# TensorE filler matmuls and matmul order around the layer-0 gate, the layer-0 FFN and the layer-1 norm transposes

A Trainium2 kernel in raw Bass, reviewed for correctness before it was run.

## The reference

~~~python
import numpy as np
import jax
import jax.numpy as jnp
def _softmax(x, axis=-1):
    return jax.nn.softmax(x, axis=axis)
def _gelu(x):
    return jax.nn.gelu(x, approximate=True)
def _silu(x):
    return jax.nn.silu(x)
def _sigmoid(x):
    return jax.nn.sigmoid(x)
def _layernorm(x, axis=-1, eps=1e-05):
    m = jnp.mean(x, axis=axis, keepdims=True)
    v = jnp.var(x, axis=axis, keepdims=True)
    return (x - m) / jnp.sqrt(v + eps)
def _scatter_add(tgt, idx, src, axis=0):
    return tgt.at[idx].add(src)
def _segment_sum(src, seg, n):
    return jax.ops.segment_sum(src, seg, n)
kernel_name = 'mk_seq_preln_d2_jaxref_r8_ee3305'
def setup_inputs(seed: int=0):
    np.random.seed(seed)
    _w = jnp.asarray
    def _L0_attn_setup():
        import jax, jax.numpy as jnp
        import numpy as np
        import math
        D_MODEL, N_HEADS, D_K, D_C, D_HR = (128, 8, 128, 32, 32)
        B, S = (4, 256)
        key = jax.random.key(seed)
        ks = jax.random.split(key, 17)
        def lin(k, fan_in, fan_out):
            lim = 1.0 / math.sqrt(fan_in)
            kw, kb = jax.random.split(k)
            W = jax.random.uniform(kw, (fan_in, fan_out), jnp.float32, -lim, lim)
            b = jax.random.uniform(kb, (fan_out,), jnp.float32, -lim, lim)
            return (W, b)
        W_DQ, b_DQ = lin(ks[0], D_MODEL, D_C)
        W_UQ, b_UQ = lin(ks[1], D_C, N_HEADS * D_K)
        W_DKV, b_DKV = lin(ks[2], D_MODEL, D_C)
        W_UK, b_UK = lin(ks[3], D_C, N_HEADS * D_K)
        W_UV, b_UV = lin(ks[4], D_C, N_HEADS * D_K)
        W_QR, b_QR = lin(ks[5], D_C, N_HEADS * D_HR)
        W_KR, b_KR = lin(ks[6], D_MODEL, D_HR)
        W_O, b_O = lin(ks[7], N_HEADS * D_K, D_MODEL)
        h_t = jax.random.normal(ks[8], (B, S, D_MODEL), jnp.float32)
        return {'h_t': h_t, 'W_DQ': W_DQ, 'b_DQ': b_DQ, 'W_UQ': W_UQ, 'b_UQ': b_UQ, 'W_DKV': W_DKV, 'b_DKV': b_DKV, 'W_UK': W_UK, 'b_UK': b_UK, 'W_UV': W_UV, 'b_UV': b_UV, 'W_QR': W_QR, 'b_QR': b_QR, 'W_KR': W_KR, 'b_KR': b_KR, 'W_O': W_O, 'b_O': b_O}
    _L0_attn_in = _L0_attn_setup()
    def _L0_ffn_setup():
        import jax, jax.numpy as jnp
        import numpy as np
        TOP_K = 2
        key = jax.random.key(seed)
        ks = jax.random.split(key, 6)
        B, S, D, BN, E = (32, 256, 128, 64, 8)
        return {'x': jax.random.normal(ks[0], (B, S, D), dtype=jnp.float32), 'gate_w': jax.random.normal(ks[1], (E, D), dtype=jnp.float32) * 0.02, 'down_w': jax.random.normal(ks[2], (E, BN, D), dtype=jnp.float32) * 0.02, 'down_b': jax.random.normal(ks[3], (E, BN), dtype=jnp.float32) * 0.02, 'up_w': jax.random.normal(ks[4], (E, D, BN), dtype=jnp.float32) * 0.02, 'up_b': jax.random.normal(ks[5], (E, D), dtype=jnp.float32) * 0.02}
    _L0_ffn_in = _L0_ffn_setup()
    def _L1_attn_setup():
        import jax, jax.numpy as jnp
        import numpy as np
        HEADS = 16
        DIM_HEAD = 64
        ANCHORS = 64
        DIM = 128
        INNER = HEADS * DIM_HEAD
        SCALE = DIM_HEAD ** (-0.5)
        key = jax.random.key(seed)
        ks = jax.random.split(key, 5)
        b, n = (8, 512)
        x = jax.random.normal(ks[0], (b, n, DIM), dtype=jnp.float32)
        W_emb = jax.random.normal(ks[1], (2 * INNER, DIM), dtype=jnp.float32) * DIM ** (-0.5)
        W_anchor = jax.random.normal(ks[2], (ANCHORS, DIM_HEAD), dtype=jnp.float32) * DIM_HEAD ** (-0.5)
        W_out = jax.random.normal(ks[3], (DIM, INNER), dtype=jnp.float32) * INNER ** (-0.5)
        b_out = jnp.zeros((DIM,), dtype=jnp.float32)
        return {'x': x, 'W_emb': W_emb, 'W_anchor': W_anchor, 'W_out': W_out, 'b_out': b_out}
    _L1_attn_in = _L1_attn_setup()
    def _L1_ffn_setup():
        import jax, jax.numpy as jnp
        import numpy as np
        B, S, D, M, E, K = (2, 256, 128, 176, 8, 2)
        key = jax.random.key(seed)
        k0, k1, k2, k3, k4 = jax.random.split(key, 5)
        scale = 0.02
        return {'x': jax.random.normal(k0, (B, S, D), dtype=jnp.float32), 'w_gate': jax.random.normal(k1, (D, E), dtype=jnp.float32) * scale, 'w_g': jax.random.normal(k2, (E, D, M), dtype=jnp.float32) * scale, 'w_u': jax.random.normal(k3, (E, D, M), dtype=jnp.float32) * scale, 'w_d': jax.random.normal(k4, (E, M, D), dtype=jnp.float32) * scale}
    _L1_ffn_in = _L1_ffn_setup()
    _d = {'L0_attn_h_t': _L0_attn_in['h_t'], 'L0_attn_W_DQ': _L0_attn_in['W_DQ'], 'L0_attn_b_DQ': _L0_attn_in['b_DQ'], 'L0_attn_W_UQ': _L0_attn_in['W_UQ'], 'L0_attn_b_UQ': _L0_attn_in['b_UQ'], 'L0_attn_W_DKV': _L0_attn_in['W_DKV'], 'L0_attn_b_DKV': _L0_attn_in['b_DKV'], 'L0_attn_W_UK': _L0_attn_in['W_UK'], 'L0_attn_b_UK': _L0_attn_in['b_UK'], 'L0_attn_W_UV': _L0_attn_in['W_UV'], 'L0_attn_b_UV': _L0_attn_in['b_UV'], 'L0_attn_W_QR': _L0_attn_in['W_QR'], 'L0_attn_b_QR': _L0_attn_in['b_QR'], 'L0_attn_W_KR': _L0_attn_in['W_KR'], 'L0_attn_b_KR': _L0_attn_in['b_KR'], 'L0_attn_W_O': _L0_attn_in['W_O'], 'L0_attn_b_O': _L0_attn_in['b_O'], 'L0_ffn_gate_w': _L0_ffn_in['gate_w'], 'L0_ffn_down_w': _L0_ffn_in['down_w'], 'L0_ffn_down_b': _L0_ffn_in['down_b'], 'L0_ffn_up_w': _L0_ffn_in['up_w'], 'L0_ffn_up_b': _L0_ffn_in['up_b'], 'L1_attn_W_emb': _L1_attn_in['W_emb'], 'L1_attn_W_anchor': _L1_attn_in['W_anchor'], 'L1_attn_W_out': _L1_attn_in['W_out'], 'L1_attn_b_out': _L1_attn_in['b_out'], 'L1_ffn_w_gate': _L1_ffn_in['w_gate'], 'L1_ffn_w_g': _L1_ffn_in['w_g'], 'L1_ffn_w_u': _L1_ffn_in['w_u'], 'L1_ffn_w_d': _L1_ffn_in['w_d']}
    _x0 = _d['L0_attn_h_t']
    _d['L0_attn_h_t'] = jax.random.normal(jax.random.fold_in(jax.random.key(seed), 1), (1, 2048, 128), dtype=_x0.dtype)
    del _x0
    return _d
def reference(L0_attn_h_t, L0_attn_W_DQ, L0_attn_b_DQ, L0_attn_W_UQ, L0_attn_b_UQ, L0_attn_W_DKV, L0_attn_b_DKV, L0_attn_W_UK, L0_attn_b_UK, L0_attn_W_UV, L0_attn_b_UV, L0_attn_W_QR, L0_attn_b_QR, L0_attn_W_KR, L0_attn_b_KR, L0_attn_W_O, L0_attn_b_O, L0_ffn_gate_w, L0_ffn_down_w, L0_ffn_down_b, L0_ffn_up_w, L0_ffn_up_b, L1_attn_W_emb, L1_attn_W_anchor, L1_attn_W_out, L1_attn_b_out, L1_ffn_w_gate, L1_ffn_w_g, L1_ffn_w_u, L1_ffn_w_d):
    def _L0_attn_ref(h_t, W_DQ, b_DQ, W_UQ, b_UQ, W_DKV, b_DKV, W_UK, b_UK, W_UV, b_UV, W_QR, b_QR, W_KR, b_KR, W_O, b_O):
        import jax, jax.numpy as jnp
        import numpy as np
        import math
        D_MODEL, N_HEADS, D_K, D_C, D_HR = (128, 8, 128, 32, 32)
        B, S = (4, 256)
        b, s, _ = h_t.shape
        c_q = h_t @ W_DQ + b_DQ
        c_kv = h_t @ W_DKV + b_DKV
        q_c = (c_q @ W_UQ + b_UQ).reshape(b, s, N_HEADS, D_K).transpose(0, 2, 1, 3)
        k_c = (c_kv @ W_UK + b_UK).reshape(b, s, N_HEADS, D_K).transpose(0, 2, 1, 3)
        v_c = (c_kv @ W_UV + b_UV).reshape(b, s, N_HEADS, D_K).transpose(0, 2, 1, 3)
        q_r = (c_q @ W_QR + b_QR).reshape(b, s, N_HEADS, D_HR).transpose(0, 2, 1, 3)
        k_r = (h_t @ W_KR + b_KR)[:, None, :, :]
        k_r = jnp.broadcast_to(k_r, (b, N_HEADS, s, D_HR))
        q = jnp.concatenate([q_c, q_r], axis=-1)
        k = jnp.concatenate([k_c, k_r], axis=-1)
        scale = 1.0 / math.sqrt(D_K + D_HR)
        scores = jnp.einsum('bhsd,bhtd->bhst', q, k) * scale
        attn = jax.nn.softmax(scores, axis=-1)
        o = jnp.einsum('bhst,bhtd->bhsd', attn, v_c)
        o = o.transpose(0, 2, 1, 3).reshape(b, s, N_HEADS * D_K)
        return o @ W_O + b_O
    def _L0_ffn_ref(x, gate_w, down_w, down_b, up_w, up_b):
        import jax, jax.numpy as jnp
        import numpy as np
        TOP_K = 2
        pooled = x.mean(axis=1)
        gate = jax.nn.softmax(pooled @ gate_w.T, axis=-1)
        top_w, top_i = jax.lax.top_k(gate, TOP_K)
        top_w = top_w / (top_w.sum(axis=-1, keepdims=True) + 1e-08)
        Wd = down_w[top_i]
        bd = down_b[top_i]
        Wu = up_w[top_i]
        bu = up_b[top_i]
        h = jax.nn.gelu(jnp.einsum('bsd,bkcd->bksc', x, Wd) + bd[:, :, None, :], approximate=False)
        h = h * top_w[:, :, None, None]
        out = jnp.einsum('bksc,bkdc->bsd', h, Wu)
        out = out + (top_w[:, :, None] * bu).sum(axis=1)[:, None, :]
        return out
    def _L1_attn_ref(x, W_emb, W_anchor, W_out, b_out):
        import jax, jax.numpy as jnp
        import numpy as np
        HEADS = 16
        DIM_HEAD = 64
        ANCHORS = 64
        DIM = 128
        INNER = HEADS * DIM_HEAD
        SCALE = DIM_HEAD ** (-0.5)
        b, n, _ = x.shape
        emb = x @ W_emb.T
        qk, v = jnp.split(emb, 2, axis=-1)
        qk = qk.reshape(b, n, HEADS, DIM_HEAD).transpose(0, 2, 1, 3)
        v = v.reshape(b, n, HEADS, DIM_HEAD).transpose(0, 2, 1, 3)
        anchor_B = qk @ W_anchor.T * SCALE
        attn = jax.nn.softmax(anchor_B, axis=-1)
        s = jnp.sum(attn, axis=-2)
        recip = s ** (-1.0)
        recip = jnp.where(jnp.isinf(recip), 0.0, recip)
        out = jnp.einsum('bhna,bhnd->bhad', attn, v)
        out = recip[..., None] * out
        out = jnp.einsum('bhna,bhad->bhnd', attn, out)
        out = out.transpose(0, 2, 1, 3).reshape(b, n, INNER)
        return out @ W_out.T + b_out
    def _L1_ffn_ref(x, w_gate, w_g, w_u, w_d):
        import jax, jax.numpy as jnp
        import numpy as np
        B, S, D, M, E, K = (2, 256, 128, 176, 8, 2)
        scores = x @ w_gate
        topk_scores, topk_idx = jax.lax.top_k(scores, K)
        topk_probs = jax.nn.softmax(topk_scores, axis=-1)
        gating = jnp.sum(jax.nn.one_hot(topk_idx, E, dtype=topk_probs.dtype) * topk_probs[..., None], axis=-2)
        hidden = jax.nn.silu(jnp.einsum('bsd,edm->ebsm', x, w_g)) * jnp.einsum('bsd,edm->ebsm', x, w_u)
        expert_out = jnp.einsum('ebsm,emd->ebsd', hidden, w_d)
        y = jnp.einsum('bse,ebsd->bsd', gating, expert_out)
        return y
    x = L0_attn_h_t
    x = x + _L0_attn_ref(_layernorm(x, axis=-1), L0_attn_W_DQ, L0_attn_b_DQ, L0_attn_W_UQ, L0_attn_b_UQ, L0_attn_W_DKV, L0_attn_b_DKV, L0_attn_W_UK, L0_attn_b_UK, L0_attn_W_UV, L0_attn_b_UV, L0_attn_W_QR, L0_attn_b_QR, L0_attn_W_KR, L0_attn_b_KR, L0_attn_W_O, L0_attn_b_O)
    x = x + _L0_ffn_ref(_layernorm(x, axis=-1), L0_ffn_gate_w, L0_ffn_down_w, L0_ffn_down_b, L0_ffn_up_w, L0_ffn_up_b)
    x = x + _L1_attn_ref(_layernorm(x, axis=-1), L1_attn_W_emb, L1_attn_W_anchor, L1_attn_W_out, L1_attn_b_out)
    x = x + _L1_ffn_ref(_layernorm(x, axis=-1), L1_ffn_w_gate, L1_ffn_w_g, L1_ffn_w_u, L1_ffn_w_d)
    return x
_drawn_inputs = setup_inputs
def setup_inputs(seed=0):
    import zlib
    import numpy as np
    out = dict(_drawn_inputs(seed))
    spreads = {'L1_attn_b_out': (0.0, 0.1)}
    factors = {'L0_attn_W_DQ': 8.0,
     'L0_attn_b_DQ': 8.0,
     'L0_attn_W_UQ': 8.0,
     'L0_attn_b_UQ': 8.0,
     'L0_attn_W_DKV': 8.0,
     'L0_attn_b_DKV': 2.761,
     'L0_attn_W_UK': 8.0,
     'L0_attn_b_UK': 8.0,
     'L0_attn_W_QR': 8.0,
     'L0_attn_b_QR': 8.0,
     'L0_attn_W_KR': 8.0,
     'L0_attn_b_KR': 8.0,
     'L0_ffn_gate_w': 2.871,
     'L0_ffn_down_w': 4.33,
     'L0_ffn_down_b': 8.0,
     'L0_ffn_up_w': 4.204,
     'L0_ffn_up_b': 2.973,
     'L1_attn_W_anchor': 8.0,
     'L1_ffn_w_gate': 8.0,
     'L1_ffn_w_g': 8.0,
     'L1_ffn_w_u': 8.0,
     'L1_ffn_w_d': 8.0}
    for name, (base, spread) in spreads.items():
        noise = np.random.default_rng([zlib.crc32(name.encode()), seed]).standard_normal(out[name].shape)
        drawn = base * np.exp(spread * noise) if base else spread * noise
        out[name] = jnp.asarray(drawn.astype(out[name].dtype))
    for name, factor in factors.items():
        out[name] = (out[name] * factor).astype(out[name].dtype)
    return out
~~~

## The kernel before

This version passed the check below.

Parts that the change does not touch are left out, as marked.

~~~python
from contextlib import ExitStack
import concourse.bass as bass
from concourse import mybir
ALU = mybir.AluOpType
ACT = mybir.ActivationFunctionType
AX = mybir.AxisListType
F32 = mybir.dt.float32
F32R = mybir.dt.float32r
U32 = mybir.dt.uint32
P = 128
BLK = 512
TPB = BLK // P
EPS = 1e-5
def build_kernel(nc, d, out):
    S, D = d["L0_attn_h_t"].shape[1:]
    NT = S // P
    NB = S // BLK
    C = d["L0_attn_W_DQ"].shape[1]
    H = d["L0_attn_W_QR"].shape[1] // C
    DK = d["L0_attn_W_UQ"].shape[1] // H
    C1 = C + 1
    KW = 2 * C
    SCALE = float(DK + C) ** -0.5
    assert D == P and DK == P and NT == 16 and H == 8 and C == 32
    ctx = ExitStack()
    with ctx:
        def sb(name, shape, dt=F32):
            return ctx.enter_context(nc.sbuf_tensor(name, shape, dt))
        def sem(name):
            return ctx.enter_context(nc.semaphore(name))
        ps = ctx.enter_context(nc.psum_tensor("ps", [P, 8, BLK], F32))
        X = sb("X", [P, NT, D])
# ... lines 33 to 35 left out
        E = d["L0_ffn_gate_w"].shape[0]
        BN = d["L0_ffn_down_w"].shape[1]
        A = d["L1_attn_W_anchor"].shape[0]
        H1 = d["L1_attn_W_out"].shape[1] // A
        HP = H1 // 2
        M1 = d["L1_ffn_w_g"].shape[2]
        CH = E * M1 // P
        NS = NB * CH
        assert E == 8 and 2 * BN == P and 2 * A == P and E * M1 == CH * P
        gate0 = sb("gate0", [E, D])
        with nc.sbuf_tensor("prb2", [P, H1, A], F32) as prb2:
# ... lines 47 to 69 left out
        with nc.sbuf_tensor("gT", [P, S], F32R) as gT:
# ... lines 71 to 74 left out
        def sb(name, shape, dt=F32, stack=prep):
            return stack.enter_context(nc.sbuf_tensor(name, shape, dt))
# ... lines 77 to 93 left out
        def sb(name, shape, dt=F32):
            return ctx.enter_context(nc.sbuf_tensor(name, shape, dt))
# ... lines 96 to 119 left out
        def sb(name, shape, dt=F32, stack=attn):
            return stack.enter_context(nc.sbuf_tensor(name, shape, dt))
        SH, ONE0, ONE1 = 3 * C, 3 * C + 1, 3 * C + 3
        KBUF = 3
# ... lines 124 to 138 left out
        E_SH, E_ONE, M_KEY, M_CQ, M_KK, B_CQ, B_CQM = range(7)
        ld_x = [sem(f"ld_x{b}") for b in range(NB)]
        ld_k, ld_p, ld_u, ld_q, ld_w = sem("ld_k"), sem("ld_p"), sem("ld_u"), sem("ld_q"), sem("ld_w")
        N_LD_K, N_LD_P, N_LD_U, N_LD_Q, N_LD_W = 3, 7, 4, 4, 5
        N_ONES, N_CONST = 16, 18
# ... lines 144 to 152 left out
        RING = NT
        CPB = NT // 2
        NBLK = H * NB
        NCHUNK = NBLK * CPB
        NG = P // C
        NW = NT // (2 * NG)
        LEAD = CPB + 2
        KLEAD = NB
# ... lines 161 to 165 left out
        U = 7
        A_BANK = (4, 2)
        KB_AT = H * C1
# ... lines 169 to 190 left out
        WHOLE, JOINED = NBLK - 6, NBLK - 4
# ... lines 192 to 229 left out
        def sb(name, shape, dt=F32):
            return late.enter_context(nc.sbuf_tensor(name, shape, dt))
# ... lines 232 to 234 left out
        with ExitStack() as over:
            w_lo = [over.enter_context(nc.sbuf_tensor(f"w_lo{n}", [P, E * M1], F32R)) for n in range(3)]
# ... lines 237 to 323 left out
        V_BANK = (1, 3, 2, 3)
        s_g1, s_whi, s_wlo, s_xo = sem("s_g1"), sem("s_whi"), sem("s_wlo"), sem("s_xo")
        TOP, EXPD, IDX, OH0, OH1, CW0, CW1 = range(7)
        AT_GATE, AT_LOGIT, AT_OH, AT_POOL, AT_GB, AT_BIAS = P, P + E, P + 2 * E, P + C, 2 * P, 3 * P
        AT_TW = D + E
# ... lines 329 to 331 left out
        with nc.sbuf_tensor("pT", [P, HP, S], F32) as pT:
# ... lines 333 to 339 left out
        GB, GR, G_FIRST, G_LAST = 1, 6, 4, 3
        ROWS0 = GB * CH + G_FIRST
        gT_rows = sb("gT_rows", [E, (NB - GB) * BLK])
        g_rows = nc.dram_tensor("g_rows", [E, (NB - GB) * BLK], F32, kind="Internal").ap()
# ... lines 344 to 357 left out
        DLAG = 3
        GATE_STEPS, READ_SCORES, DIFF = 11, 2, 4
        NORM_BANK, SCORE_BANK, GATE_BANK = (4, 5, 4, 7), (6, 7, 6, 7), (0, 7, 7, 7)
        SCALE1 = float(A) ** -0.5
        LAG1 = 3
        FMAX = 3.4028234663852886e38
# ... lines 364 to 371 left out
        with nc.Block() as block:
# ... lines 373 to 1267 left out
            def _(pe):
# ... lines 1269 to 1273 left out
                def weights_T(j, w):
                    for h in range(H):
                        last = pe.transpose(ps[:, 4 + j, h * C1:(h + 1) * C1], w[:, h * DK:(h + 1) * DK], ident[0:C1, 0:C1])
                    last.then_inc(s_wT_ps, 1)
                def spin(count, bank):
                    for _ in range(count):
                        pe.matmul(ps[:, bank, 0:P], ident[:, :], ident[:, :], start=True, stop=True)
# ... lines 1281 to 1387 left out
                                             start=(g == 0), stop=(g == len(parts) - 1))
                    last.then_inc(s_ones, 1)
                def last_totals(g):
                    n = NBLK - 1
                    if g == 0:
                        bank_read(("sums", n))
                    pe.wait_ge(s_exp, NT * n + NG * (g + 1))
                    for x in range(NG):
                        last = pe.matmul(ps[C * x:C * (x + 1), BANK["sums", n], :], ones_v[:, :], prob[:, (NT * n + NG * g + x) % RING, :],
                                         start=(g == 0), stop=(g == NG - 1))
                    if g == NG - 1:
                        last.then_inc(s_ones, 1)
                def last_denominators():
                    pe.wait_ge(s_densb, NBLK)
                    for i in range(TPB):
                        last = pe.matmul(ps[:, BANK["sums", NBLK - 1], i:i + 1], den_sb[:, i * P:(i + 1) * P], mean_v[:, :], start=True, stop=True)
                    last.then_inc(s_den_ps, 1)
                pe.wait_ge(s_const, 2)
                spin(14, U)
                rows_T(0)
                pe.wait_ge(ld_k, 16 * N_LD_K)
                pe.wait_ge(s_zero, 2)
                pe.wait_ge(s_hT, 1)
                latents(0, 0)
                rows_T(1)
                pe.wait_ge(ld_u, 16 * N_LD_U)
                weights_T(0, uq)
                weights_T(1, uk)
                pe.wait_ge(s_hT, 2)
                latents(1, U)
                queries(0, 3)
                rows_T(2)
                pe.wait_ge(s_wT, 2)
                pe.wait_ge(s_place, 1)
                pe.wait_ge(ld_q, 16 * N_LD_Q)
                absorbed(0)
                key_biases(0, 6)
                rows_T(3)
                pe.wait_ge(s_wal, 1)
                pe.wait_ge(s_kk, 1)
                pe.wait_ge(s_cq, 1)
                keys(0, 3)
                pe.wait_ge(s_kk, 2)
                keys(1, 5)
                pe.wait_ge(ld_w, 16 * N_LD_W)
                pe.wait_ge(s_kb, 1)
                weights_T(2, uv)
                pe.wait_ge(s_hT, 3)
                latents(2, 0)
                pe.wait_ge(s_hT, 4)
                latents(3, 2)
                rows(0)
                pe.wait_ge(s_wT, 3)
                rows(1)
                pe.wait_ge(s_kk, 3)
                keys(2, U)
                pe.wait_ge(s_kk, 4)
                keys(3, 0)
                chunks_read(1)
                rows(2)
                chunks_read(2)
                rows(3)
                for h in range(H):
                    last = pe.matmul(ps[0:1, 1, 0:D], uvT[:, h, C:C1], w_o[:, h, :], start=(h == 0), stop=(h == H - 1))
                last.then_inc(s_b_ps, 1)
                chunks_read(3)
                rows(4)
                chunks_read(4)
                rows(5)
                absorbed(1)
                chunks_read(5)
                rows(6)
                pe.wait_ge(s_gb, 1)
                key_biases(1, 1)
                pe.wait_ge(s_const, N_ONES)
                pe.matmul(ps[:, 1, 0:D], ones_row[:, :], g_b[:, :], start=True, stop=True).then_inc(s_b_ps, 1)
                chunks_read(6)
                rows(7)
                queries(1, 0)
                for t in range(2 * TPB):
                    values(t)
                chunks_read(7)
                rows(8)
                chunks_read(8)
                rows(9)
                for t in range(2 * TPB, 3 * TPB):
                    values(t)
                pe.wait_ge(s_kb, 3)
                pe.wait_ge(s_gbias, 1)
                pe.wait_ge(s_cq, 2)
                pe.wait_ge(s_wal, 2)
                for n in range(NBLK):
                    for slot in range(CPB):
                        scores(n, 2 * slot)
                        for lin in row_pairs(n, slot):
                            bank_read(("rows", 2 * lin))
                            half_rows(lin, 0)
                        scores(n, 2 * slot + 1)
                        for lin in row_pairs(n, slot):
                            bank_read(("rows", 2 * lin + 1))
                            half_rows(lin, 1)
                        for e in key_parts(n, slot):
                            bank_read(("keys", e))
                            keys(e, BANK["keys", e])
                        if slot == 0 and n < 2:
                            bank_read(("queries", n + 2))
                            queries(n + 2, BANK["queries", n + 2])
                        if slot == 1 and n == 0:
                            for t in range(3 * TPB, NT):
                                last = values(t)
                            last.then_inc(s_val_ps, 1)
                        if slot == 5 and n == 0:
                            bank_read(("folded", 0))
                            bank_read(("folded", 1))
                            folded()
                        if slot == 1 and 5 <= n < NBLK - 2:
                            output(n - 5)
                        if (slot == 6 and n == NBLK - 3) or (slot == 1 and n == NBLK - 2):
                            output(n - 4)
                        if slot == 3 and n == NBLK - 2:
                            output(n - 3)
                        if slot == 6 and n == NBLK - 2:
                            output(n - 2)
                        if slot == 6:
                            weighted(n, 0)
                        if slot == 6 and 3 <= n < NBLK - 3:
                            totals(n - 3)
                        if slot == 6 and n == NBLK - 3:
                            totals(n - 2)
                        if slot == 6 and n == NBLK - 1:
                            last_totals(0)
                            last_totals(1)
                        if slot == 1 and n >= 1:
                            weighted(n - 1, 1)
                        if slot == 1 and n == NBLK - 3:
                            totals(n - 3)
                        if slot == 1 and n >= NBLK - 2:
                            totals(n - 2)
                        if n == NBLK - 1:
                            if slot == 2:
                                output(n - 2)
                            elif slot == 4:
                                totals(n - 1)
                                bank_read(("norm", 0))
                                ln0_pe(pe, 0, 3)
                            elif slot == 7:
                                output(n - 1)
                                last_totals(2)
                                bank_read(("norm", 1))
                                ln0_pe(pe, 1, 4)
                                weigh(n, range(2 * NG, 3 * NG))
                last_totals(3)
                weigh(NBLK - 1, range(3 * NG, NT))
                pe.wait_ge(s_exp, NT * NBLK)
                pe.wait_ge(ld_l1a, 16 * N_LD_L1A)
                pe.wait_ge(ld_l0, 16 * N_LD_L0)
                last_denominators()
                output(NBLK - 1)
                pe.transpose(ps[0:A, 0, 0:A], anchor[:, :], ident[0:A, 0:A])
                pe.transpose(ps[:, 0, AT_GATE:AT_GATE + E], gate0[:, :], ident[0:E, 0:E]).then_inc(s_an_ps, 1)
                for j in range(E // 2):
                    last = pe.transpose(ps[:, 7, j * P:(j + 1) * P], up0[:, 2 * j:2 * (j + 1), :].rearrange("p e c -> p (e c)"), ident[:, :])
                last.then_inc(s_up_ps, 1)
                pe.wait_ge(ln0["hT"], NB + 1)
                ln0_pe(pe, 2, 3)
                for m in range(2):
                    for q in range(4):
                        hp = 4 * m + q
                        last = pe.transpose(ps[:, 1 + m, q * P:(q + 1) * P], w_out[:, hp * P:(hp + 1) * P], ident[:, :])
                    last.then_inc(s_wo_ps, 1)
                def anchor_weights(m):
                    if m == 0:
                        pe.wait_ge(s_upx, 1)
                    else:
                        pe.wait_ge(s_acc, NBLK)
                    for q in range(4):
                        last = pe.matmul(ps[:, 7 - 2 * m, q * P:(q + 1) * P], emb[:, 4 * m + q, :], anchors2[:, :], start=True, stop=True)
                    last.then_inc(s_wa_ps, 1)
                def value(r, q):
                    h = 8 * (r // 2) + 2 * q + r % 2
                    side = slice((h % 2) * A, (h % 2 + 1) * A)
                    return pe.matmul(ps[:, V_BANK[r], q * P:(q + 1) * P], emb[side, HP + h // 2, :], w_oT[side, h // 2, :], start=True, stop=True)
                def values1(r):
                    if r == 1:
                        pe.wait_ge(s_sdT, 1)
                    elif r == 2:
                        pe.wait_ge(s_suT, 1)
                    else:
                        pe.wait_ge(s_wv, 2)
                    for q in range(4):
                        last = value(r, q)
                    last.then_inc(s_wv_ps, 1)
                pe.wait_ge(s_an, 3)
                anchor_weights(0)
                anchor_weights(1)
                spin(8, 6)
                pe.wait_ge(ln0["hn"], 2 * NT)
                for t in range(NT - TPB, NT):
                    last = pe.matmul(ps[:, 0, AT_POOL:AT_POOL + C], hn[:, t, :], ones_v[:, :], start=(t == NT - TPB), stop=(t == NT - 1))
                last.then_inc(s_pool_ps, 1)
                pe.wait_ge(s_pooled, 2)
                pe.matmul(ps[0:1, 0, AT_LOGIT:AT_LOGIT + E], pooled[:, :], gate0T[:, :], start=True, stop=True).then_inc(s_lg, 1)
                pe.wait_ge(ln0["hT"], NB + 2)
                ln0_pe(pe, 3, 4)
                pe.wait_ge(s_wo, 2)
                value(0, 0)
                value(0, 1)
                def hidden(b):
                    pe.wait_ge(ln0["hT"], NB + b + 1)
                    if b == 0:
                        pe.wait_ge(s_acc, NBLK)
                    elif b == 1:
                        pe.wait_ge(s_wa_lo, 1)
                    else:
                        pe.wait_ge(s_h0, b - 1)
                    pe.matmul(ps[:, 6 + b % 2, :], sel_dT[:, :], hT[:, b, :], start=True, stop=True).then_inc(s_h0_ps, 1)
                def up(b):
                    pe.wait_ge(s_h0, b + 1)
                    if b == 0:
                        pe.wait_ge(ln0["hT"], NB + NB)
                    else:
                        pe.wait_ge(s_x2, b)
                    for i in range(TPB):
                        last = pe.matmul(ps[:, 4, i * P:(i + 1) * P], hid0[:, b % 2, i * P:(i + 1) * P], sel_uT[:, :], start=True, stop=True)
                    last.then_inc(s_y0_ps, 1)
                def ln1_T(b):
                    if b == 0:
                        pe.wait_ge(s_wa_lo, 2)
                    elif b < 3:
                        pe.wait_ge(s_h0, b + 2)
                    else:
                        pe.wait_ge(ln1["lo"], 1)
                    ln1_pe(pe, b, T1_BANK[b])
                pe.wait_ge(s_oh, 1)
                picks = g8[:, OH0:OH1 + 1, :].rearrange("p k (j a) -> p a j k", a=2)
                for a in range(2):
                    pe.matmul(ps[a * BN:(a + 1) * BN, 0, AT_OH:AT_OH + E], ones_row[:, 0:BN], picks[:, a], start=True, stop=True).then_inc(s_oh_ps, 1)
                value(0, 2)
                value(0, 3).then_inc(s_wv_ps, 1)
                spin(2, 6)
                pe.wait_ge(ln0["hT"], NB + 3)
                pe.wait_ge(s_pick, 1)
                masks = [sel[:, j, :, :].rearrange("p k c -> p (k c)") for j in range(E // 2)]
                for j in range(E // 2):
                    last = pe.matmul(ps[:, 3, 0:P], down0[:, j, :], masks[j], start=(j == 0), stop=(j == E // 2 - 1))
                last.then_inc(s_sd_ps, 1)
                for j in range(E // 2):
                    last = pe.matmul(ps[:, 2, D:D + 1], masks[j], down0_b[:, j:j + 1], start=(j == 0), stop=(j == E // 2 - 1))
                last.then_inc(s_su_ps, 1)
                pe.wait_ge(s_sdT, 1)
                hidden(0)
                pe.wait_ge(s_gv, 10)
                pe.matmul(ps[0:E, 0, AT_GB:AT_GB + P], g8[:, IDX, :], ones_row[:, :], start=True, stop=True).then_inc(s_gb_ps, 1)
                pe.wait_ge(s_selb, 1)
                pe.wait_ge(s_upx, 1)
                for j in range(E // 2):
                    last = pe.matmul(ps[:, 2, 0:D], masks[j], up_x[:, j, :], start=(j == 0), stop=(j == E // 2 - 1))
                for k in range(2):
                    pe.matmul(ps[k * BN:(k + 1) * BN, 2, AT_TW:AT_TW + 1], ones_row[:, 0:BN], g1[:, 5 + k:6 + k], start=True, stop=True).then_inc(s_tw_ps, 1)
                hidden(1)
                pe.wait_ge(s_gbc, 1)
                pe.matmul(ps[:, 0, AT_BIAS:AT_BIAS + D], gb[:, :], up0_b[:, :], start=True, stop=True).then_inc(s_b0_ps, 1)
                pe.wait_ge(s_suT, 1)
                up(0)
                hidden(2)
                up(1)
                hidden(3)
                values1(1)
                up(2)
                ln1_T(0)
                up(3)
                values1(2)
                ln1_T(1)
                pe.wait_ge(s_wv, 1)
                pe.wait_ge(s_b0, 1)
                for t in range(NT + LAG1):
                    if t == 1:
                        values1(3)
                        ln1_T(2)
                        pe.wait_ge(s_wv, 4)
                    elif t == 3:
                        ln1_T(3)
                    if t < NT:
                        if t >= 2:
                            pe.wait_ge(s_cen, t - 1)
                        if t % TPB == 0:
                            pe.wait_ge(ln1["lo"], t // TPB + 1)
                        for x, (h_part, w_part) in enumerate(((hT_hi, w_a_hi), (hT_hi, w_a_lo), (hT_lo, w_a_hi))):
                            for m in range(2):
                                last = pe.matmul(ps[:, 2 * (t % 2) + m, :], h_part[:, t * P:(t + 1) * P],
                                                 w_part[:, m * BLK:(m + 1) * BLK], start=(x == 0), stop=(x == 2))
                        last.then_inc(s_ls, 1)
                    if t >= LAG1:
                        u = t - LAG1
                        if u == 0:
                            spin(2, 4)
                        pe.wait_ge(s_nr, u + 1)
                        if u == 0:
                            pe.wait_ge(ln1["lo"], NB)
                            pe.wait_ge(s_h0, NB)
                        pu = nrm[u % 3][:, :, :].rearrange("p h a -> p (h a)")
                        for m in range(2):
                            if u >= 1:
                                pe.wait_ge(s_pT, HP * (u - 1) + 4 * (m + 1))
                            for q in range(4):
                                c0 = (4 * m + q) * P
                                last = pe.transpose(ps[:, 6 + m, q * P:(q + 1) * P], pu[:, c0:c0 + P], ident[:, :])
                            last.then_inc(s_pT_ps, 1)
                            last = pe.matmul(ps[:, 4 + m, :], hn[:, u, :], pu[:, m * BLK:(m + 1) * BLK], start=(u == 0),
                                             stop=(u == NT - 1))
                            if u == NT - 1 and m == 0:
                                last.then_inc(s_yh, 1)
                        last.then_inc(s_y_ps, 1)
                for h in range(H1):
                    if h % 8 == 0:
                        pe.wait_ge(s_yT0 if h == 0 else s_yT, 1)
                    half = slice((h % 2) * A, (h % 2 + 1) * A)
                    hp = h // 2
                    last = pe.matmul(ps[half, hp // 4, (hp % 4) * P:(hp % 4 + 1) * P], yT[:, h * A:(h + 1) * A], w_v[:, h, :],
                                     start=True, stop=True)
                    if h % 8 == 7:
                        last.then_inc(s_z_ps, 1)
                def output1(b, i):
                    if b >= 2 and i == 0:
                        pe.wait_ge(s_x3, b - 1)
                    for hp in range(HP):
                        if b == 0 and i == 0 and hp % 4 == 0:
                            pe.wait_ge(s_z, hp // 4 + 1)
                        last = pe.matmul(ps[:, 2 + b % 2, i * P:(i + 1) * P], pT[:, hp, b * BLK + i * P:b * BLK + (i + 1) * P],
                                         zz[:, hp, :], start=(hp == 0), stop=(hp == HP - 1))
                    if i == TPB - 1:
                        last.then_inc(s_o1_ps, 1)
                def norm_T(b):
                    if b == 2:
                        pe.wait_ge(ln2["lo"], 1)
                    elif b == 3:
                        pe.wait_ge(s_d1, GATE_STEPS + READ_SCORES)
                    ln2_pe(pe, b, NORM_BANK[b])
                def gate_scores(b):
                    pe.wait_ge(ln2["lo"], b + 1)
                    if b == 2:
                        pe.wait_ge(s_d1, READ_SCORES)
                    for i in range(TPB):
                        cols = slice(b * BLK + i * P, b * BLK + (i + 1) * P)
                        o = ps[:, SCORE_BANK[b], i * E:(i + 1) * E]
                        pe.matmul(o, hT_hi[:, cols], gate1_hi[:, :], start=True, stop=False)
                        pe.matmul(o, hT_hi[:, cols], gate1_lo[:, :], start=False, stop=False)
                        last = pe.matmul(o, hT_lo[:, cols], gate1_hi[:, :], start=False, stop=True)
                    last.then_inc(s_sc1, 1)
                def gates_T(b):
                    pe.wait_ge(s_d1, GATE_STEPS * (b + 1))
                    if b == 1:
                        pe.wait_ge(s_d1, 3 * GATE_STEPS + READ_SCORES)
                    elif b == 2:
                        pe.wait_ge(s_gtl, 2)
                    elif b == 3:
                        pe.wait_ge(s_gt, 3)
                    for i in range(TPB):
                        last = pe.transpose(ps[0:E, GATE_BANK[b], i * P:(i + 1) * P], gw[:, b, i, :], ident[:, :])
                    last.then_inc(s_gt_ps, 1)
                def split(out_ps, w, x_hi, x_lo, start=True, stop=True):
                    pe.matmul(out_ps, w[0], x_hi, start=start, stop=False)
                    pe.matmul(out_ps, w[1], x_hi, start=False, stop=False)
                    return pe.matmul(out_ps, w[0], x_lo, start=False, stop=stop)
                def gates(n):
                    b, c = n // CH, n % CH
                    if n >= 2:
                        pe.wait_ge(s_hid, n - 1)
                    if c == 0:
                        pe.wait_ge(s_gtl, b + 1)
                    elif n == NS - G_LAST:
                        pe.wait_ge(s_gtl, 3)
                    pe.matmul(ps[:, 4 + n % 2, :], sp_f[:, c * P:(c + 1) * P], gT[:, b * BLK:(b + 1) * BLK],
                              start=True, stop=True).then_inc(s_bp, 1)
                for i in range(TPB):
                    output1(0, i)
                for i in range(TPB):
                    output1(1, i)
                norm_T(0)
                output1(2, 0)
                output1(2, 1)
                gate_scores(0)
                output1(2, 2)
                norm_T(1)
                output1(2, 3)
                output1(3, 0)
                gate_scores(1)
                output1(3, 1)
                gates_T(0)
                output1(3, 2)
                norm_T(2)
                output1(3, 3)
                pe.wait_ge(s_gtl, 1)
                pe.wait_ge(ln2["lo"], 1)
                pe.wait_ge(s_wlo, 3)
                for n in range(NS + DLAG):
                    if n == 1:
                        gate_scores(2)
                    elif n == 2:
                        norm_T(3)
                    elif n == 6:
                        gate_scores(3)
                    elif n == 8:
                        gates_T(1)
                    elif n == 10:
                        gates_T(2)
                    elif n == 12:
                        gates_T(3)
                    if n < NS:
                        b, c = n // CH, n % CH
                        cols, w_cols = slice(b * BLK, (b + 1) * BLK), slice(c * P, (c + 1) * P)
                        if n >= 2:
                            pe.wait_ge(s_sil, n - 1)
                        if c == 0:
                            pe.wait_ge(ln2["lo"], b + 1)
                        split(ps[:, n % 2, :], (w_hi[0][:, w_cols], w_lo[0][:, w_cols]), hT_hi[:, cols], hT_lo[:, cols]).then_inc(s_gp, 1)
                        if n >= 2:
                            pe.wait_ge(s_pr1, n - 1)
                        else:
                            pe.wait_ge(s_x3, 3 + n)
                        split(ps[:, 2 + n % 2, :], (w_hi[1][:, w_cols], w_lo[1][:, w_cols]), hT_hi[:, cols], hT_lo[:, cols]).then_inc(s_up, 1)
                        if n < 2:
                            pe.wait_ge(ln2["lo"], 3 - n)
                        if by_product(n):
                            gates(n)
                    if n >= DLAG:
                        u = n - DLAG
                        b, c = u // CH, u % CH
                        w_cols = slice(c * P, (c + 1) * P)
                        pe.wait_ge(s_hlo, u + 1)
                        if u == 0:
                            pe.wait_ge(s_d1, 2 * GATE_STEPS + READ_SCORES)
                        if c == 0 and b >= 1:
                            pe.wait_ge(s_yT1, b)
                        split(ps[:, 6, :], (w_hi[2][:, w_cols], w_lo[2][:, w_cols]), hid_hi[:, u % 4, :], hid_lo[:, u % 4, :],
                              start=(c == 0), stop=(c == CH - 1)).then_inc(s_dn, 1)
                        if c == 1 and b >= 1 or u == NS - 1:
                            o = b if u == NS - 1 else b - 1
                            pe.wait_ge(s_yT1, o + 1)
                            if o == 0:
                                pe.wait_ge(s_gtl, 3)
                            else:
                                pe.wait_ge(s_x4, o)
                            for i in range(TPB):
                                last = pe.transpose(ps[:, 7, i * P:(i + 1) * P], y_T[:, i * P:(i + 1) * P], ident[:, :])
                            last.then_inc(s_yt_ps, 1)
_INS = ['L0_attn_h_t', 'L0_attn_W_DQ', 'L0_attn_b_DQ', 'L0_attn_W_UQ', 'L0_attn_b_UQ', 'L0_attn_W_DKV',
        'L0_attn_b_DKV', 'L0_attn_W_UK', 'L0_attn_b_UK', 'L0_attn_W_UV', 'L0_attn_b_UV', 'L0_attn_W_QR',
        'L0_attn_b_QR', 'L0_attn_W_KR', 'L0_attn_b_KR', 'L0_attn_W_O', 'L0_attn_b_O', 'L0_ffn_gate_w',
        'L0_ffn_down_w', 'L0_ffn_down_b', 'L0_ffn_up_w', 'L0_ffn_up_b', 'L1_attn_W_emb', 'L1_attn_W_anchor',
        'L1_attn_W_out', 'L1_attn_b_out', 'L1_ffn_w_gate', 'L1_ffn_w_g', 'L1_ffn_w_u', 'L1_ffn_w_d']
_OUTS = [((1, 2048, 128), 'float32')]
def kernel(**inputs):
    import numpy as _np
    import concourse.bacc as _bacc
    from concourse import mybir as _mybir
    from concourse.bass_utils import run_bass_kernel_spmd as _run
    nc = _bacc.Bacc("TRN2", target_bir_lowering=False, num_devices=1)
    arrays, tensors = {}, {}
    for name in _INS:
        a = _np.ascontiguousarray(inputs[name])
        arrays[f"in_{name}_dram"] = a
        tensors[name] = nc.dram_tensor(f"in_{name}_dram", a.shape, _mybir.dt.from_np(a.dtype), kind="ExternalInput").ap()
    outs = []
    for i, (shape, dtype) in enumerate(_OUTS):
        dt = _mybir.dt.from_np(_np.dtype(dtype))
        outs.append(nc.dram_tensor(f"out_{i}_dram", shape, dt, kind="ExternalOutput").ap())
    build_kernel(nc, tensors, outs[0])
    r = _run(nc, [arrays], core_ids=[0])
    got = tuple(r.results[0][f"out_{i}_dram"] for i in range(len(_OUTS)))
    return got[0]
~~~

## The change

The change keeps the TensorE array busy through the short waits between the end of layer-0 attention and the layer-1 anchor logits, so that its clock is less likely to drop back. It adds dummy identity matmuls (`spin`) after the pooling sum, after the one-hot broadcast, between `hidden(2)` and `up(1)`, and before `ln1_T(1)`, each into a PSUM bank taken to be idle there. It also issues `up(2)` ahead of `values1(1)`, so the FFN result of block 2 reaches the residual sooner. The arithmetic of the kernel is meant to stay the same.

~~~diff
--- before.py
+++ after.py
@@ -1584,8 +1584,9 @@
                 pe.wait_ge(ln0["hn"], 2 * NT)
                 for t in range(NT - TPB, NT):
                     last = pe.matmul(ps[:, 0, AT_POOL:AT_POOL + C], hn[:, t, :], ones_v[:, :], start=(t == NT - TPB), stop=(t == NT - 1))
                 last.then_inc(s_pool_ps, 1)
+                spin(2, 6)
                 pe.wait_ge(s_pooled, 2)
                 pe.matmul(ps[0:1, 0, AT_LOGIT:AT_LOGIT + E], pooled[:, :], gate0T[:, :], start=True, stop=True).then_inc(s_lg, 1)
                 pe.wait_ge(ln0["hT"], NB + 2)
                 ln0_pe(pe, 3, 4)
@@ -1623,9 +1624,9 @@
                 for a in range(2):
                     pe.matmul(ps[a * BN:(a + 1) * BN, 0, AT_OH:AT_OH + E], ones_row[:, 0:BN], picks[:, a], start=True, stop=True).then_inc(s_oh_ps, 1)
                 value(0, 2)
                 value(0, 3).then_inc(s_wv_ps, 1)
-                spin(2, 6)
+                spin(4, 6)
                 pe.wait_ge(ln0["hT"], NB + 3)
                 pe.wait_ge(s_pick, 1)
                 masks = [sel[:, j, :, :].rearrange("p k c -> p (k c)") for j in range(E // 2)]
                 for j in range(E // 2):
@@ -1649,15 +1650,17 @@
                 pe.matmul(ps[:, 0, AT_BIAS:AT_BIAS + D], gb[:, :], up0_b[:, :], start=True, stop=True).then_inc(s_b0_ps, 1)
                 pe.wait_ge(s_suT, 1)
                 up(0)
                 hidden(2)
+                spin(3, 5)
                 up(1)
                 hidden(3)
+                up(2)
                 values1(1)
-                up(2)
                 ln1_T(0)
                 up(3)
                 values1(2)
+                spin(2, 7)
                 ln1_T(1)
                 pe.wait_ge(s_wv, 1)
                 pe.wait_ge(s_b0, 1)
                 for t in range(NT + LAG1):
~~~

## The check

The check is the build for the chip, then a run in the instruction-level simulator with its race detector on. The run must end, and the outputs must be finite and agree with the reference within bounds. The ways it can end:

A. it passes
B. a data race: two accesses to the same memory (SBUF, PSUM or DRAM) that nothing orders, a PSUM bank conflict among them
C. a semaphore race: a wait that different increments can meet, or an increment or clear that is not ordered with a wait and can change what the wait sees
D. deadlock or hang: instructions wait on each other for ever, whether the build finds the cycle, the simulator stops, or the run times out
E. NaN or inf turns up in an output or on the way
F. wrong values: finite, but they differ from the reference by more than the check allows
G. a read of memory that was never written or still holds another tile's data, or an access out of bounds
H. the build refuses the kernel: no space, an operand or instruction that the hardware rules do not allow, or a check of the builder such as low-precision accumulation
I. the chip stops the program with an error

## The review, before the run

Only the PE stream changes. No semaphore gains or loses an increment, because `spin` signals nothing. Two things can break: a spin may land in a bank that another engine still reads, or the reorder may close a wait cycle. Every `spin` overwrites `ps[:, bank, 0:P]` on all 128 partitions with `start=True`.

**Bank 6, `spin(2, 6)` after the pool.** `spin(8, 6)` already runs a few lines earlier, behind `pe.wait_ge(s_acc, NBLK)` in `anchor_weights(1)`. The visible PE code puts nothing consumable in bank 6 until `hidden(0)`. Safe.

**Bank 6, `spin(2, 6)` to `spin(4, 6)`.** Same bank and place, still before `hidden(0)`. Safe.

**Bank 7, `spin(2, 7)`.** The live content is `hidden(3)` (6 + 3 % 2 = 7). Its reader raises `s_h0` to 4, and `up(3)`, two calls earlier, has waited `pe.wait_ge(s_h0, b + 1)`, which is 4. The next user appears to be `ln1_T(2)`, which also asks for `s_h0` 4. Safe.

**Bank 5, `spin(3, 5)`.** `anchor_weights(1)` writes bank 7 − 2·1 = 5, all 512 columns. It is read elsewhere to make the high and low halves of the anchor weights, and `s_wa_lo` is then raised to 2. The next PE write to bank 5 before the change is evidently `ln1_T(0)`, which first waits `pe.wait_ge(s_wa_lo, 2)`.

The spin sits well ahead of that line. The waits passed by then include:
- `s_wa_lo` 1, in `hidden(1)`, which frees bank 7 only;
- `s_gbc` 1 and `s_suT` 1;
- `s_h0` 1 and `ln0["hT"]` 8.

None of these names the bank-5 read. The spin is ordered only if one of the waits passed by then also implies, directly or through another engine's waits, that the second low half has been made. No shown line says so. A natural place for that off-critical subtract is the gap after `sel_uT` is made, while `up(0)` runs, which would be concurrent with the spin.

If the order is missing, TensorE writes a bank that VectorE or ScalarE is reading. The Trainium skill's PSUM page says this is a collision even at disjoint columns. Columns 0:128 here are the logit weights of heads 8 and 9. A late read would give an identity block, or identity minus the high half, so wrong values would follow as well. Bank 3 was provably free, since `s_sdT` had already been waited.

**Reorder of `up(2)` and `values1(1)`.** `up(2)` needs `s_h0` 3 and `s_x2` 2, which come from `hidden(2)` and `up(1)`; both are issued earlier. A deadlock needs the engine behind one of those signals to wait first for `s_wv_ps` 2. That would put the evacuation of `values1(1)` before work whose inputs PE already issued ahead of it, which is unlikely.

Banks 4 and 3 keep their own waits, and `values1(1)` still precedes `values1(2)` and `values1(3)`, so the counts on `s_wv_ps` are met in the same order. `hid0[:, b % 2]` reuse follows the same `up` order.

**Accumulation bits.** No open accumulation group lives in bank 5, 6 or 7 at any spin, so clearing the written-bits there harms nothing. Bank 0, which holds the pool sum, is untouched.

**Build and operands.** `spin` has the same operands as the calls that already build. Bank indices stay below 8 and the width is 128 columns.

**Numerics.** No live result changes, unless bank 5 is overwritten early.

The least trusted place is `spin(3, 5)`, because the wait that guards its bank appears only later, in `ln1_T(0)`. It may be covered by the other engine's program order, but nothing shown closes it.

A 39%, B 48%, C 1%, D 5%, E 1%, F 4%, G 1%, H 1%, I 0%

Forecast: B

## The result

The version failed with a data race.

~~~text
PsumBankConflict: PSUM bank conflict (core 0): PE WRITE(ps) and the earlier DVE READ(ps) both use PSUM bank 5, partitions 0-31, and nothing orders them: the earlier instruction is DVE instruction #862 and engine PE is only synchronized with DVE instructions through #861. Two engines may not access one 2048-byte PSUM bank within the same 32-partition quadrant at the same time, reads included and whether or not their bytes overlap (here partitions 0-127 on DVE and 0-127 on PE): the bank is one single-ported RAM per partition and the hardware does not arbitrate. On trn2 the NEFF runs to completion and NRT reports TRAINIUM_NC_ERROR_TYPE_PSUM_COLLISION (NRT_EXEC_COMPLETED_WITH_ERR, code 1004), a colliding read can return corrupted data and a colliding Activation or DVE write is mostly dropped; measured for every pairing of a PE write, an Activation read or write and a DVE read or write in one block, clean across quadrants and across banks. Order the two with a semaphore wait, or put them on different banks. (neuron-cc's scheduler fences such pairs, in a pass concourse does not run; Tile serializes the accesses to each PSUM bank.)
Prior Instruction I-5256 : DVE TensorTensor wait:S[s_wa2]>=2 out=[dt.float32r@w_a_lo_set+512:[[1024, 128], [1, 512]]] in=[dt.float32@ps_set+2560:[[4096, 128], [1, 512]], dt.float32@w_a_hi_set+512:[[1024, 128], [1, 512]]] op=AluOpType.subtract  update:S[s_wa_lo]++1
Current Instruction I-9596 :  PE Matmult out=[dt.float32@ps_set+2560:[[4096, 128], [1, 128]]] in=[dt.float32@ident_set:[[128, 128], [1, 128]], dt.float32@ident_set:[[128, 128], [1, 128]]] start_tensor_calc=True stop_tensor_calc=True tile_size=(128, 128) tile_position=(0, 0) 
~~~

## The repair

A later version passed the same check. Against the failing version:

~~~diff
--- before.py
+++ after.py
@@ -1645,18 +1645,19 @@
                     last = pe.matmul(ps[:, 2, 0:D], masks[j], up_x[:, j, :], start=(j == 0), stop=(j == E // 2 - 1))
                 for k in range(2):
                     pe.matmul(ps[k * BN:(k + 1) * BN, 2, AT_TW:AT_TW + 1], ones_row[:, 0:BN], g1[:, 5 + k:6 + k], start=True, stop=True).then_inc(s_tw_ps, 1)
                 hidden(1)
                 pe.wait_ge(s_gbc, 1)
                 pe.matmul(ps[:, 0, AT_BIAS:AT_BIAS + D], gb[:, :], up0_b[:, :], start=True, stop=True).then_inc(s_b0_ps, 1)
                 pe.wait_ge(s_suT, 1)
                 up(0)
                 hidden(2)
+                pe.wait_ge(s_wa_lo, 2)
                 spin(3, 5)
                 up(1)
                 hidden(3)
                 up(2)
                 values1(1)
                 ln1_T(0)
                 up(3)
                 values1(2)
                 spin(2, 7)
~~~

## Why

The fault is `spin(3, 5)`, inserted between `hidden(2)` and `up(1)`. Each of its three matmuls writes `ident` times `ident` into `ps[:, 5, 0:P]`. At that point in the PE stream, nothing has told PE that the last read of bank 5 is over.

**What was live in bank 5.** `anchor_weights(1)` writes bank 7 − 2·1 = 5, in four blocks of 128 columns. The tool names the reader: a DVE `TensorTensor` subtract with input `ps_set+2560` and width 512. Since 2560 = 5 × 512, this is the whole of bank 5. It subtracts `w_a_hi_set+512` and writes `w_a_lo_set+512`, which is the second half of the low part of the anchor weights. On completion it does `S[s_wa_lo]++1`.

**What PE had waited for.** In PE order, `hidden(1)` waits `pe.wait_ge(s_wa_lo, 1)`, which covers the first half, in bank 7. The wait that covers the second half, `pe.wait_ge(s_wa_lo, 2)`, stands in `ln1_T(0)`. In the failing version `ln1_T(0)` comes after `spin(3, 5)`, `up(1)`, `hidden(3)`, `up(2)` and `values1(1)`.

The waits between `hidden(1)` and the spin are `s_gbc`, `s_suT`, the `s_h0` and `ln0["hT"]` waits of `up(0)`, and the waits of `hidden(2)`. None of them covers the subtract. The tool puts a number on it: the subtract is DVE instruction #862, and PE is synchronized with DVE "only … through #861". So PE may start writing bank 5 while DVE is still reading it.

The version before the change had no spin here. In the lines shown, PE used bank 5 again only behind that wait in `ln1_T(0)`. `T1_BANK` is left out, so that `ln1_T(0)` itself writes bank 5 is an inference.

**The repair.** One line, `pe.wait_ge(s_wa_lo, 2)`, goes in front of `spin(3, 5)`. The subtract raises that semaphore when it completes, and this is the second increment: `hidden(1)` uses count 1 for the first half. With the wait in place, every spin matmul comes after the read has finished.

The subtract itself waits for `S[s_wa2]>=2`. By its name and place this marks the high half as made; the line that raises it is left out. If so, the wait also orders whatever read bank 5 to make the high half.

This is a cure. It adds the missing ordering on the real reader and does not hide the access from the checker. The same count was already awaited in `ln1_T(0)`, so the repair asks for an existing demand earlier. The passing run shows that it closes no cycle.

**Lines that have nothing to do with it.** The repair keeps `spin(2, 6)`, `spin(4, 6)`, `spin(2, 7)` and the exchange of `up(2)` with `values1(1)` unchanged, and the check passes with them.

**Not settled.** Which of the three spin matmuls the tool flagged is not printed. Nor is it shown which DVE instruction is #861. How much the earlier wait costs in time is not shown. Moving the spin to another bank would be an alternative only if that bank is free there (not run).

## On a chip

It would do harm on a chip whenever the two accesses overlap in time: the Trainium skill's PSUM page says a TensorE write and a VectorE read on one bank and quadrant raise an error with status 1004, and the colliding read mostly gets wrong data. By the code, a subtract that reads after the spin would also take identity values in place of the anchor weights of the first 128 columns. Whether the timings do overlap on a chip is not shown.

## The review in hindsight

The review chose the right letter and the right line. The deciding step was to ask, for each spin, which wait frees its bank, and to find that bank 5 is freed by `s_wa_lo` 2, "which first waits" only in `ln1_T(0)`, while PE had so far passed only `s_wa_lo` 1. The tool's message has exactly this shape: the low-half subtract reads bank 5 and raises `s_wa_lo`.

A kept 39%. The review listed waits PE had passed and found that none of those named the bank-5 read. That left a possible ordering through the other engine's program order, which the printed code could not rule out because the DVE lines are left out. The sentence about "a natural place for that off-critical subtract" was a guess about the DVE stream, not a reading of it.

The other spins and the reorder were judged safe, and the passing repair keeps all of them.

## What to carry to other kernels

A dummy matmul is a real PSUM write, so treat its bank like any other destination: find the last access by each other engine and the wait that proves it done, and check that this wait comes before the dummy in PE order. A wait that guards the bank's next real use does not protect a write inserted ahead of it. When one semaphore counts several reads, check the count: here 1 freed bank 7 and only 2 freed bank 5. Disjoint columns are no defence, because the bank and quadrant are what collide.
